# A change to a kernel

A Trainium2 kernel in Tile for eight cores. Each change is traced through the code before it is run; then its result is given, and at the end why.

## The inputs

From the reference program:

~~~python
kernel_name = 'mk_seq_postln_d1_jaxref_r4_8599d7'
~~~

The reference program's inputs, by name, type and shape, before any split over the cores:

~~~text
L0_attn_x: bfloat16 [8, 1024, 256]
L0_attn_wq: bfloat16 [256, 64]
L0_attn_bq: bfloat16 [64]
L0_attn_wk: bfloat16 [256, 64]
L0_attn_bk: bfloat16 [64]
L0_attn_wv: bfloat16 [256, 64]
L0_attn_bv: bfloat16 [64]
L0_attn_wo: bfloat16 [64, 256]
L0_attn_bo: bfloat16 [256]
L0_ffn_wqkv: bfloat16 [2, 256, 1536]
L0_ffn_q_scale: bfloat16 [2, 64]
L0_ffn_k_scale: bfloat16 [2, 64]
L0_ffn_wo: bfloat16 [2, 512, 256]
L0_ffn_ln_g: bfloat16 [2, 256]
L0_ffn_ln_b: bfloat16 [2, 256]
L0_ffn_w1: bfloat16 [2, 256, 1364]
L0_ffn_b1: bfloat16 [2, 1364]
L0_ffn_w2: bfloat16 [2, 682, 256]
L0_ffn_b2: bfloat16 [2, 256]
~~~

## The kernel

This version passes the check below.

~~~python
import ml_dtypes
import numpy as np
from concourse import mybir
DT = mybir.dt
BF = DT.bfloat16
F32 = DT.float32
AF = mybir.ActivationFunctionType
ALU = mybir.AluOpType
T = 1024
E = 256
CH = [384, 384, 256]
NCH = len(CH)
T0 = [sum(CH[:c]) for c in range(NCH)]
C = max(CH)
NT = C // 128
HID = 682
HT = 6
NEG = -1e30
LNEXP = "natural_log_exp_and_others"
def input_shard_spec():
    return {"L0_attn_x": (("core_a", "core_b", "hbm"), None, None)}
def _consts():
    d = np.arange(0, 64, 2, dtype=np.float64)
    inv = 1.0 / 10000.0 ** (d / 64)
    t = np.arange(T, dtype=np.float64)
    fr = (t[:, None].astype(np.float32) * inv[None, :].astype(np.float32)).astype(np.float64)
    base = (d + 0.4 * 64) / (1.4 * 64)
    power = (t - T // 2) / 64.0
    sc = base[None, :] ** power[:, None]
    cos, sin = np.cos(fr), np.sin(fr)
    tabs = [cos * sc, sin * sc, cos / sc, sin / sc]
    tab = np.stack([np.tile(a.T, (4, 1)) for a in tabs], axis=1)
    tab = tab.reshape(128, 4 * T)
    p = np.arange(128)
    ident = np.eye(128)
    k = p % 64
    off = np.arange(64)
    mask_l = np.where(off[None, :] >= k[:, None], 0.0, NEG)
    mask_r = np.where(off[None, :] <= k[:, None], 0.0, NEG)
    ones_d = np.zeros((128, 32))
    ones_d[:64, :16] = 1
    ones_d[64:, 16:] = 1
    ones_s = np.zeros((128, 32))
    for h in range(4):
        ones_s[32 * h : 32 * h + 32, 8 * h : 8 * h + 8] = 1
    caus = np.where(np.arange(128)[None, :] >= p[:, None], 0.0, NEG)
    shift = (p[:, None] == np.arange(128)[None, :] - 1).astype(np.float64)
    carry = np.zeros((128, 128))
    carry[127, 0] = 1
    unshift = shift.T
    uncarry = carry.T
    misc = np.concatenate(
        [ident, mask_l, mask_r, ones_d, ones_s, caus, shift, carry, unshift, uncarry], axis=1
    )
    return tab.astype(ml_dtypes.bfloat16), misc.astype(ml_dtypes.bfloat16)
def kernel(tc, ins, outs):
    nc = tc.nc
    out = outs[0]
    V, A, G, PE = nc.vector, nc.scalar, nc.gpsimd, nc.tensor
    tab_np, misc_np = _consts()
    tab_d = nc.inline_tensor(tab_np)
    misc_d = nc.inline_tensor(misc_np)
    with (
        tc.sbuf_pool(name="cst", bufs=1) as cst,
        tc.sbuf_pool(name="wrk", bufs=2) as wrk,
        tc.psum_pool(name="ps", bufs=3) as psp,
    ):
        def mm(name):
            return psp.tile([128, 512], F32, name=name, tag="mm")
        x = ins["L0_attn_x"]
        xr = x[0, :, :].rearrange("(t p) e -> p t e", p=128)
        xn = wrk.tile([128, 8, E], BF, name="xn", tag="xn", bufs=1)
        n0 = CH[0] // 128
        misc = cst.tile([128, 960], BF, name="misc")
        nc.scalar.dma_start(out=misc[:], in_=misc_d[:, :])
        nc.sync.dma_start(out=xn[:, 0:n0, :], in_=xr[:, 0:n0, :])
        ident = misc[:, 0:128]
        mask2 = misc[:, 128:256].rearrange("p (s q) -> p s q", s=2)
        ones_d = misc[:, 256:288]
        ones_s = misc[:, 288:320]
        caus = misc[:, 320:448]
        shm, crm, ush, ucr = (misc[:, 448 + 128 * i : 576 + 128 * i] for i in range(4))
        wA = cst.tile([128, 2, 128], BF, name="wA")
        wB = cst.tile([128, 2, 128], BF, name="wB")
        wq_r = ins["L0_attn_wq"][:, :].rearrange("(k p) h -> p k h", p=128)
        wk_r = ins["L0_attn_wk"][:, :].rearrange("(k p) h -> p k h", p=128)
        nc.scalar.dma_start(out=wA[:, :, 0:64], in_=wq_r)
        nc.scalar.dma_start(out=wA[:, :, 64:128], in_=wk_r)
        wv0 = cst.tile([128, 2, 64], BF, name="wv0")
        nc.scalar.dma_start(out=wv0[:], in_=ins["L0_attn_wv"][:, :].rearrange("(k p) h -> p k h", p=128))
        bqk = cst.tile([128, 2], BF, name="bqk")
        bq, bk = ins["L0_attn_bq"], ins["L0_attn_bk"]
        nc.sync.dma_start(out=bqk[0:64, 0:1], in_=bq[:].unsqueeze(1))
        nc.sync.dma_start(out=bqk[64:128, 0:1], in_=bk[:].unsqueeze(1))
        nc.sync.dma_start(out=bqk[0:64, 1:2], in_=bk[:].unsqueeze(1))
        nc.sync.dma_start(out=bqk[64:128, 1:2], in_=bq[:].unsqueeze(1))
        nc.sync.dma_start(out=xn[:, n0:8, :], in_=xr[:, n0:8, :])
        V.tensor_copy(wB[:, :, 0:64], wA[:, :, 64:128])
        V.tensor_copy(wB[:, :, 64:128], wA[:, :, 0:64])
        bqf = cst.tile([128, 2], F32, name="bqf")
        V.tensor_copy(bqf[:], bqk[:])
        woa = cst.tile([65, 257], BF, name="woa")
        V.memset(woa[0:64, 256:257], 0.0)
        V.memset(woa[64:65, 256:257], 1.0)
        nc.sync.dma_start(out=woa[0:64, 0:256], in_=ins["L0_attn_wo"][:, :])
        bvp = cst.tile([64, 65], BF, name="bvp")
        V.memset(bvp[:], 0.0)
        nc.sync.dma_start(out=bvp[:, 64:65], in_=ins["L0_attn_bv"][:].unsqueeze(1))
        bo = cst.tile([65, 256], BF, name="bo")
        nc.sync.dma_start(out=bo[64:65, :], in_=ins["L0_attn_bo"][:].unsqueeze(0))
        wqkv, wqk, w1, w2, wo = [], [], [], [], []
        tab = cst.tile([128, 4, T], BF, name="tab")
        scb = cst.tile([128, 2, 4], BF, name="scb")
        b1b = cst.tile([128, 2, 2, HT], BF, name="b1b")
        G.memset(b1b[:], 0.0)
        lnb = cst.tile([128, 2, 2, 2], BF, name="lnb")
        wst = []
        def load_qkv(l):
            a = wrk.tile([128, 2, 1024], BF, name="wst", tag="wst", bufs=1)
            wr = ins["L0_ffn_wqkv"][l].rearrange("(k p) n -> p k n", p=128)
            nc.sync.dma_start(out=a[:], in_=wr[:, :, 0:1024])
            v = cst.tile([128, 2, 512], BF, name=f"wvl{l}")
            nc.sync.dma_start(out=v[:], in_=wr[:, :, 1024:1536])
            wqkv.append(v)
            b = cst.tile([128, 2, 2, 2, 2, 128], BF, name=f"wqk{l}")
            for qk in range(2):
                for j in range(2):
                    for kh in range(2):
                        src = a[:, kh, 512 * qk + 256 * j : 512 * qk + 256 * j + 256].rearrange("p (h a d) -> p a h d", h=4, a=2)
                        G.tensor_copy(b[:, kh, qk, j].rearrange("p a (h d) -> p a h d", h=4), src)
            wqk.append(b)
        def load_ffn(l):
            a = cst.tile([128, 4, E], BF, name=f"wo{l}")
            nc.sync.dma_start(out=a[:], in_=ins["L0_ffn_wo"][l].rearrange("(k p) n -> p k n", p=128))
            wo.append(a)
            a = cst.tile([128, 2, 2 * HID], BF, name=f"w1{l}")
            nc.sync.dma_start(out=a[:], in_=ins["L0_ffn_w1"][l].rearrange("(k p) n -> p k n", p=128))
            w1.append(a)
            a = cst.tile([128, 6, E], BF, name=f"w2{l}")
            nc.sync.dma_start(out=a[:, 0:5, :], in_=ins["L0_ffn_w2"][l, 0:640].rearrange("(k p) n -> p k n", p=128))
            nc.sync.dma_start(out=a[0:42, 5, :], in_=ins["L0_ffn_w2"][l, 640:682])
            nc.sync.dma_start(out=a[42:43, 5, :], in_=ins["L0_ffn_b2"][l].unsqueeze(0))
            w2.append(a)
        load_qkv(0)
        for g in range(4):
            for qk, nm in enumerate(("L0_ffn_q_scale", "L0_ffn_k_scale")):
                nc.sync.dma_start(
                    out=scb[32 * g : 32 * g + 32, qk, :],
                    in_=ins[nm][:, :].flatten().rearrange("(g d) -> d g", d=32),
                )
        nc.sync.dma_start(out=tab[:], in_=tab_d[:, :].rearrange("p (a t) -> p a t", a=4))
        for l in range(2):
            for ag in range(2):
                o = ag * HID
                nc.sync.dma_start(
                    out=b1b[:, l, ag, 0:5],
                    in_=ins["L0_ffn_b1"][l, o : o + 640].rearrange("(i p) -> p i", p=128),
                )
                nc.sync.dma_start(
                    out=b1b[0:42, l, ag, 5:6], in_=ins["L0_ffn_b1"][l, o + 640 : o + 682].unsqueeze(1)
                )
            nc.sync.dma_start(out=lnb[:, l, 0, :], in_=ins["L0_ffn_ln_g"][l].rearrange("(k p) -> p k", p=128))
            nc.sync.dma_start(out=lnb[:, l, 1, :], in_=ins["L0_ffn_ln_b"][l].rearrange("(k p) -> p k", p=128))
        load_ffn(0)
        load_qkv(1)
        load_ffn(1)
        scf = cst.tile([128, 2, 4], F32, name="scf")
        nscf = cst.tile([128, 2, 4], F32, name="nscf")
        b1f = cst.tile([128, 2, 2, HT], F32, name="b1f")
        lnf = cst.tile([128, 2, 2, 2], F32, name="lnf")
        def small_scales():
            G.tensor_copy(scf[:], scb[:])
            G.tensor_scalar(out=nscf[:], in0=scb[:], scalar1=-1.0, scalar2=None, op0=ALU.mult)
        def small_biases():
            G.tensor_copy(b1f[:], b1b[:])
            G.tensor_copy(lnf[:], lnb[:])
        nhalf = cst.tile([128, 4], F32, name="nhalf")
        V.memset(nhalf[:], -0.5)
        lnr_b = cst.tile([128, 1], F32, name="lnr_b")
        V.memset(lnr_b[:], 0.5 * 17 * float(np.log(2.0)))
        def ln_stats(src, name):
            st = wrk.tile([128, 4, 6], F32, name="st", tag="st")
            mv = wrk.tile([128, 4, 2], F32, name="mv", tag="mv")
            rs = wrk.tile([128, 4], F32, name="rs", tag="rs")
            n = len(src)
            for i, s in enumerate(src):
                V.bn_stats(out=st[:, i, :], in_=s)
                V.bn_aggr(out=mv[:, i, :], in_=st[:, i, :])
            ve = wrk.tile([128, 4], F32, name="ve", tag="ve")
            V.tensor_scalar(out=ve[:, 0:n], in0=mv[:, 0:n, 1], scalar1=1e-5, scalar2=None, op0=ALU.add)
            G.tensor_tensor(out=rs[:, 0:n], in0=ve[:, 0:n], in1=nhalf[:, 0:n], op=ALU.pow)
            return mv, rs
        A.preload_act_table_set(LNEXP)
        X1 = [cst.tile([128, CH[c] // 128, E], BF, name=f"X1_{c}") for c in range(NCH)]
        S = [cst.tile([128, CH[c] // 128, E], BF, name=f"S_{c}") for c in range(NCH)]
        tail = cst.tile([1, NCH, 128], BF, name="tail")
        xT = wrk.tile([128, 2, T], BF, name="xT", tag="xT", bufs=1)
        qkA = cst.tile([128, T], BF, name="qkA")
        qkB = cst.tile([128, T], BF, name="qkB")
        v1 = cst.tile([128, 8, 65], BF, name="v1")
        V.memset(v1[:, :, 64:65], 1.0)
        def l0_bias():
            pb = mm("pb")
            PE.matmul(pb[0:65, 0:256], lhsT=bvp[:], rhs=woa[0:64, 0:256], start=True, stop=True)
            V.tensor_tensor(out=woa[64:65, 0:256], in0=pb[64:65, 0:256], in1=bo[64:65, :], op=ALU.add)
        def l0_proj(c):
            n, t0 = CH[c], T0[c]
            nt, i0 = n // 128, t0 // 128
            for kh in range(2):
                pt = psp.tile([128, 4, 128], BF, name="pt", tag="mm")
                for i in range(nt):
                    PE.transpose(pt[:, i, :], xn[:, i0 + i, 128 * kh : 128 * kh + 128], ident)
                V.tensor_copy(xT[:, kh, t0 : t0 + n], pt[:, 0:nt, :].rearrange("p a b -> p (a b)"))
            for w, dst, bi in ((wA, qkA, 0), (wB, qkB, 1)):
                pq = mm("pq")
                for kh in range(2):
                    PE.matmul(pq[:, 0:n], lhsT=w[:, kh, :], rhs=xT[:, kh, t0 : t0 + n], start=kh == 0, stop=kh == 1)
                A.activation(dst[:, t0 : t0 + n], pq[:, 0:n], AF.Identity, bias=bqf[:, bi : bi + 1])
            yield
            pv = mm("pv")
            for i in range(nt):
                for kh in range(2):
                    PE.matmul(
                        pv[:, 64 * i : 64 * i + 64],
                        lhsT=xT[:, kh, t0 + 128 * i : t0 + 128 * i + 128],
                        rhs=wv0[:, kh, :],
                        start=kh == 0,
                        stop=kh == 1,
                    )
            V.tensor_copy(v1[:, i0 : i0 + nt, 0:64], pv[:, 0 : 64 * nt].rearrange("p (a b) -> p a b", a=nt))
            yield
        def l0_attn(c):
            C, t0 = CH[c], T0[c]
            nt, i0 = C // 128, t0 // 128
            zp = psp.tile([128, 512], F32, name="zp", tag="o", bufs=2)
            nk = i0 + nt
            pend = None
            def av(kt, pp, n):
                PE.matmul(zp[0:65, C - n : C], lhsT=v1[:, kt, :], rhs=pp[:, 0:n], start=kt == 0, stop=kt == nk - 1)
            for kt in range(nk):
                q0 = max(128 * kt, t0)
                n = t0 + C - q0
                sp = mm("sp")
                ks = slice(128 * kt, 128 * kt + 128)
                qs = slice(q0, q0 + n)
                diag = q0 == 128 * kt
                if kt % 2 == 0:
                    PE.matmul(sp[:, 0:n], lhsT=qkB[0:64, ks], rhs=qkA[0:64, qs], start=True, stop=not diag)
                else:
                    PE.matmul(sp[:, 0:n], lhsT=qkA[64:128, ks], rhs=qkB[64:128, qs], start=True, stop=not diag)
                if diag:
                    PE.matmul(sp[:, 0:128], lhsT=ident, rhs=caus, start=False, stop=True)
                pp = wrk.tile([128, 512], BF, name="pp", tag="pp", bufs=4)
                A.activation(pp[:, 0:n], sp[:, 0:n], AF.Exp, scale=0.125)
                if pend is not None:
                    av(*pend)
                pend = (kt, pp, n)
                yield
            av(*pend)
            zs = wrk.tile([65, C], BF, name="zs", tag="zs")
            V.tensor_copy(zs[:], zp[0:65, 0:C])
            us = wrk.tile([128, NT, E], BF, name="us", tag="us", bufs=1)
            rd = wrk.tile([128, 4], F32, name="rd0", tag="rd0")
            for i in range(nt):
                yp = mm("yp")
                PE.matmul(yp[:, 0:257], lhsT=zs[:, 128 * i : 128 * i + 128], rhs=woa[:], start=True, stop=True)
                V.reciprocal(rd[:, i : i + 1], yp[:, 256:257])
                V.scalar_tensor_tensor(
                    out=us[:, i, :], in0=yp[:, 0:256], scalar=rd[:, i : i + 1], in1=xn[:, i0 + i, :],
                    op0=ALU.mult, op1=ALU.add,
                )
            yield
            mv, rs = ln_stats([us[:, i, :] for i in range(nt)], "l0")
            for i in range(nt):
                V.tensor_scalar(
                    out=X1[c][:, i, :], in0=us[:, i, :], scalar1=mv[:, i, 0:1], scalar2=rs[:, i : i + 1],
                    op0=ALU.subtract, op1=ALU.mult,
                )
            G.tensor_copy(S[c][:, :, 0:128], X1[c][:, :, 0:128])
            sh = mm("sh")
            for i in range(nt):
                k = i0 + i
                prev = X1[c][:, i - 1, 128:256] if i else (X1[c - 1][:, CH[c - 1] // 128 - 1, 128:256] if c else None)
                o = sh[:, 128 * i : 128 * i + 128]
                PE.matmul(o, lhsT=shm, rhs=X1[c][:, i, 128:256], start=True, stop=prev is None)
                if prev is not None:
                    PE.matmul(o, lhsT=crm, rhs=prev, start=False, stop=True)
            A.activation(S[c][:, :, 128:256], sh[:, 0:C].rearrange("p (a b) -> p a b", b=128), AF.Copy)
            tl = mm("tl")
            PE.matmul(tl[0:1, 0:128], lhsT=ident[:, 127:128], rhs=X1[c][:, nt - 1, 128:256], start=True, stop=True)
            V.tensor_copy(tail[:, c, :], tl[0:1, 0:128])
            yield
        def make_tabs(l, c):
            res = []
            ts = slice(T0[c], T0[c] + CH[c])
            for qk in range(2):
                ct = wrk.tile([128, 2, CH[c]], BF, name=f"ct{qk}", tag=f"ct{qk}", bufs=2)
                st = wrk.tile([128, 2, CH[c]], BF, name=f"st{qk}", tag=f"st{qk}", bufs=2)
                for h in range(2):
                    V.tensor_scalar(out=ct[:, h, :], in0=tab[:, 2 * qk, ts], scalar1=scf[:, qk, 2 * l + h : 2 * l + h + 1], scalar2=None, op0=ALU.mult)
                    sg = scf if h == 0 else nscf
                    V.tensor_scalar(out=st[:, h, :], in0=tab[:, 2 * qk + 1, ts], scalar1=sg[:, qk, 2 * l + h : 2 * l + h + 1], scalar2=None, op0=ALU.mult)
                res.append((ct, st))
            return res
        KR = [[None] * NCH for _ in range(2)]
        QR = [[None] * NCH for _ in range(2)]
        VV = [[None] * NCH for _ in range(2)]
        OT = [[None] * NCH for _ in range(2)]
        GA = [[None] * NCH for _ in range(2)]
        def transpose_in(src, dst, nt, evac):
            for kh in range(2):
                pt = psp.tile([128, 4, 128], BF, name="pt", tag="mm")
                for i in range(nt):
                    PE.transpose(pt[:, i, :], src[:, i, 128 * kh : 128 * kh + 128], ident)
                evac(dst[:, kh, :], pt[:, 0:nt, :].rearrange("p a b -> p (a b)"), kh)
        def proj(l, c):
            C = CH[c]
            hT = wrk.tile([128, 2, C], BF, name="hT", tag="hT", bufs=3)
            transpose_in(S[c], hT, C // 128, lambda o, i, kh: V.tensor_copy(o, i))
            tabs = make_tabs(l, c)
            yield
            raws = []
            ssq = mm("ssq")
            for qk in range(2):
                raw = wrk.tile([128, 2, 2, C], BF, name="raw", tag="raw", bufs=2)
                sq = wrk.tile([128, 2, 2, C], BF, name="sq", tag="sq", bufs=2)
                for j in range(2):
                    for half in range(2):
                        pq = mm("pq")
                        for kh in range(2):
                            PE.matmul(pq[:, 0:C], lhsT=wqk[l][:, kh, qk, j, half, :], rhs=hT[:, kh, :], start=kh == 0, stop=kh == 1)
                        A.activation(raw[:, j, half, :], pq[:, 0:C], AF.Copy)
                    G.tensor_tensor(out=sq[:, j], in0=raw[:, j], in1=raw[:, j], op=ALU.mult)
                    yield
                raws.append((raw, sq))
            vv = wrk.tile([128, C // 64, 256], BF, name="vv", tag="vv", bufs=3)
            for tp in range(C // 128):
                pv = mm("pv")
                for ti in range(2):
                    t = 2 * tp + ti
                    for kh in range(2):
                        for j in range(2):
                            PE.matmul(
                                pv[64 * j : 64 * j + 64, 256 * ti : 256 * ti + 256],
                                lhsT=hT[:, kh, 64 * t : 64 * t + 64],
                                rhs=wqkv[l][:, kh, 256 * j : 256 * j + 256],
                                start=kh == 0, stop=kh == 1, tile_position=(0, 64 * j),
                            )
                A.activation(vv[:, 2 * tp : 2 * tp + 2, :], pv[:].rearrange("p (a b) -> p a b", a=2), AF.Copy)
                if tp % 2 == 0:
                    yield
            VV[l][c] = vv
            for half in range(2):
                for qk in range(2):
                    for j in range(2):
                        g = 2 * qk + j
                        PE.matmul(ssq[32 * g : 32 * g + 32, 0:C], lhsT=ones_s, rhs=raws[qk][1][:, j, half, :], start=half == 0, stop=half == 1, tile_position=(0, 32 * g))
            sqc = wrk.tile([128, C], F32, name="sqc", tag="sqc", bufs=1)
            V.tensor_scalar(out=sqc[:], in0=ssq[:, 0:C], scalar1=1e-24, scalar2=None, op0=ALU.max)
            lnq = wrk.tile([128, C], F32, name="lnq", tag="lnq", bufs=1)
            A.activation(lnq[:], sqc[:], AF.Ln, scale=float(2.0**17))
            rq = wrk.tile([128, C], BF, name="rq", tag="rq")
            A.activation(rq[:], lnq[:], AF.Exp, scale=-0.5, bias=lnr_b[:])
            yield
            rbs = []
            for qk in range(2):
                rb = wrk.tile([128, 2, C], BF, name="rb", tag="rb")
                for j in range(2):
                    g = 2 * qk + j
                    src = rq[32 * g : 32 * g + 32, :].rearrange("(h r) t -> h r t", r=8)[:, 0:1, :].to_broadcast([4, 32, C])
                    nc.sync.dma_start(out=rb[:, j, :], in_=src)
                rbs.append(rb)
            for qk in range(2):
                ct, st = tabs[qk]
                raw = raws[qk][0]
                t1 = wrk.tile([128, 2, 2, C], BF, name="t1", tag="t1", bufs=1)
                t2 = wrk.tile([128, 2, 2, C], BF, name="t2", tag="t2", bufs=1)
                V.tensor_tensor(out=t1[:], in0=raw[:], in1=ct[:].unsqueeze(1).to_broadcast([128, 2, 2, C]), op=ALU.mult)
                V.tensor_tensor(out=t2[:], in0=raw[:], in1=st[:].unsqueeze(1).to_broadcast([128, 2, 2, C]), op=ALU.mult)
                V.tensor_tensor(out=t1[:, :, 0, :], in0=t1[:, :, 0, :], in1=t2[:, :, 1, :], op=ALU.add)
                V.tensor_tensor(out=t1[:, :, 1, :], in0=t1[:, :, 1, :], in1=t2[:, :, 0, :], op=ALU.add)
                fr = wrk.tile([128, 2, 2, C], BF, name=f"fr{qk}", tag=f"fr{qk}", bufs=2 + qk)
                V.tensor_tensor(out=fr[:], in0=t1[:], in1=rbs[qk][:].unsqueeze(2).to_broadcast([128, 2, 2, C]), op=ALU.mult)
                (QR if qk == 0 else KR)[l][c] = fr
                yield
        WH = {}
        for c in range(NCH):
            for i in range(CH[c] // 64):
                WH[T0[c] // 64 + i] = (c, i)
        def attend(l, c):
            C, t0 = CH[c], T0[c]
            ot = wrk.tile([128, 4, C + 1], BF, name="ot", tag="ot", bufs=3)
            if c == 0:
                G.memset(ot[:, :, 0:1], 0.0)
            else:
                G.tensor_copy(ot[:, :, 0:1], OT[l][c - 1][:, :, CH[c - 1] : CH[c - 1] + 1])
            OT[l][c] = ot
            tiles = list(range(max(0, t0 // 64 - 2), (t0 + C) // 64))
            steps = [tiles[i : i + 2] for i in range(0, len(tiles), 2)]
            for rp in range(2):
                ox = psp.tile([128, 512], F32, name="ox", tag="o", bufs=2)
                oy = psp.tile([128, 512], F32, name="oy", tag="o", bufs=2)
                dps = psp.tile([128, 512], F32, name="dps", tag="d", bufs=1)
                started = set()
                def scores(st):
                    rng = []
                    for t in st:
                        q0 = max(64 * t, t0)
                        q1 = min(64 * t + 192, t0 + C)
                        rng.append((t, q0, q1, q0 - 64 * t))
                    lt = [ti for ti, (t, q0, q1, o) in enumerate(rng) if o == 0]
                    rt = [ti for ti, (t, q0, q1, o) in enumerate(rng) if q1 == 64 * t + 192]
                    sps = [psp.tile([128, 512], F32, name="sps", tag="s", bufs=2) for _ in range(2)]
                    for sp in sps:
                        v = sp[:, 0:384].rearrange("p (t s q) -> p t s q", t=2, s=3)
                        if lt == rt:
                            PE.matmul(
                                v[:, lt[0] : lt[-1] + 1, 0:3:2, :], lhsT=ident,
                                rhs=mask2.unsqueeze(1).to_broadcast([128, len(lt), 2, 64]),
                                start=True, stop=False, skip_group_check=True,
                            )
                        else:
                            first = True
                            for tls, sd in ((lt, 0), (rt, 1)):
                                if tls:
                                    PE.matmul(
                                        v[:, tls[0] : tls[-1] + 1, 2 * sd, :], lhsT=ident,
                                        rhs=mask2[:, sd, :].unsqueeze(1).to_broadcast([128, len(tls), 64]),
                                        start=first, stop=False, skip_group_check=True,
                                    )
                                    first = False
                    for ti, (t, q0, q1, o) in enumerate(rng):
                        n = q1 - q0
                        kc, tl = WH[t]
                        kr = KR[l][kc]
                        for half in range(2):
                            for rj in ((0, 0), (1, 1), (0, 1), (1, 0)):
                                r = 2 * rp + rj[0]
                                j = rj[1]
                                PE.matmul(
                                    sps[rj[0]][64 * j : 64 * j + 64, 192 * ti + o : 192 * ti + o + n],
                                    lhsT=kr[32 * r : 32 * r + 32, j, half, 64 * tl : 64 * tl + 64],
                                    rhs=QR[l][c][32 * r : 32 * r + 32, j, half, q0 - t0 : q1 - t0],
                                    start=False, stop=half == 1 and ti == len(rng) - 1, tile_position=(32 * r, 64 * j),
                                    skip_group_check=True,
                                )
                    pts = []
                    for ri in range(2):
                        p = wrk.tile([128, 2, 192], BF, name="p", tag="p", bufs=6)
                        pf = p[:].rearrange("p a b -> p (a b)")
                        if all(q1 - q0 == 192 for _, q0, q1, _ in rng):
                            A.activation(pf, sps[ri][:, 0:384], AF.Exp, scale=8.0)
                        else:
                            for ti, (t, q0, q1, o) in enumerate(rng):
                                s = slice(192 * ti + o, 192 * ti + o + q1 - q0)
                                A.activation(pf[:, s], sps[ri][:, s], AF.Exp, scale=8.0)
                        pts.append(p)
                    return rng, pts
                def values(rng, pts, last):
                    for ti, (t, q0, q1, o) in enumerate(rng):
                        n = q1 - q0
                        fin_t = last and ti == len(rng) - 1
                        kc, tl = WH[t]
                        vv = VV[l][kc]
                        for ri, j, op in ((0, 0, ox), (1, 1, oy), (0, 1, oy), (1, 0, ox)):
                            r = 2 * rp + ri
                            PE.matmul(
                                op[64 * ri : 64 * ri + 64, q0 - t0 : q1 - t0],
                                lhsT=vv[64 * j : 64 * j + 64, tl, 64 * r : 64 * r + 64],
                                rhs=pts[ri][64 * j : 64 * j + 64, ti, o : o + n],
                                start=(ri, j) not in started, stop=fin_t, tile_position=(64 * j, 64 * ri),
                                skip_group_check=True,
                            )
                            started.add((ri, j))
                    for ti, (t, q0, q1, o) in enumerate(rng):
                        fin_t = last and ti == len(rng) - 1
                        for ri in range(2):
                            PE.matmul(
                                dps[32 * ri : 32 * ri + 32, q0 - t0 : q1 - t0],
                                lhsT=ones_d, rhs=pts[ri][:, ti, o : o + q1 - q0],
                                start=("d", ri) not in started, stop=fin_t, tile_position=(0, 32 * ri),
                                skip_group_check=True,
                            )
                            started.add(("d", ri))
                pend = None
                for st in steps:
                    cur = scores(st)
                    if pend is not None:
                        values(*pend, False)
                    pend = cur
                    yield
                values(*pend, True)
                ld = wrk.tile([64, C], F32, name="ld", tag="ld", bufs=1)
                A.activation(ld[:], dps[0:64, 0:C], AF.Ln)
                rd = wrk.tile([64, C], BF, name="rd", tag="rd")
                A.activation(rd[:], ld[:], AF.Exp, scale=-1.0)
                rdb = wrk.tile([128, 2, C], BF, name="rdb", tag="rdb")
                for j, op in ((0, ox), (1, oy)):
                    src = rd[:].rearrange("(h r) t -> h r t", r=32)[:, 16 * j : 16 * j + 1, :].to_broadcast([2, 64, C])
                    nc.sync.dma_start(out=rdb[:, j, :], in_=src)
                    V.tensor_tensor(out=ot[:, 2 * j + rp, 1 : C + 1], in0=op[:, 0:C], in1=rdb[:, j, :], op=ALU.mult)
                yield
        def residual(c, pair, lhs_rhs):
            py = mm("py")
            for k, i in enumerate(pair):
                PE.matmul(py[:, 256 * k : 256 * k + 256], lhsT=ident, rhs=S[c][:, i, :], start=True, stop=False, skip_group_check=True)
                for half in range(2):
                    o = 128 * i + 1 - half
                    ops = lhs_rhs(o, half)
                    for p, (lhs, rhs) in enumerate(ops):
                        PE.matmul(
                            py[:, 256 * k + 128 * half : 256 * k + 128 * half + 128], lhsT=lhs, rhs=rhs,
                            start=False, stop=p == len(ops) - 1, skip_group_check=True,
                        )
            n = len(pair)
            A.activation(
                S[c][:, pair[0] : pair[0] + n, :], py[:, 0 : 256 * n].rearrange("p (a b) -> p a b", a=n), AF.Copy
            )
        def pairs(c):
            nt = CH[c] // 128
            return [list(range(i, min(i + 2, nt))) for i in range(0, nt, 2)]
        def wo_res(l, c):
            ot = OT[l][c]
            tail_add(c, l, ot, wo[l], [128] * 4)
            for pair in pairs(c):
                residual(c, pair, lambda o, half: [
                    (ot[:, p, o : o + 128], wo[l][:, p, 128 * half : 128 * half + 128]) for p in range(4)
                ])
                yield
        KP = [128] * 5 + [HID - 640]
        def ffn1(l, c):
            C = CH[c]
            nt = C // 128
            mv, rs = ln_stats([S[c][:, i, :] for i in range(nt)], "f")
            hn = wrk.tile([128, nt, E], BF, name="hn", tag="hn", bufs=1)
            for i in range(nt):
                V.tensor_scalar(
                    out=hn[:, i, :], in0=S[c][:, i, :], scalar1=mv[:, i, 0:1], scalar2=rs[:, i : i + 1],
                    op0=ALU.subtract, op1=ALU.mult,
                )
            hT = wrk.tile([128, 2, C], BF, name="hT", tag="hT", bufs=3)
            transpose_in(
                hn, hT, nt,
                lambda o, i, kh: V.tensor_scalar(
                    out=o, in0=i, scalar1=lnf[:, l, 0, kh : kh + 1], scalar2=lnf[:, l, 1, kh : kh + 1],
                    op0=ALU.mult, op1=ALU.add,
                ),
            )
            ga = wrk.tile([128, HT, C + 1], BF, name="ga", tag="ga", bufs=3)
            G.memset(ga[32:64, 5, :], 1.0)
            if c == 0:
                G.memset(ga[:, :, 0:1], 0.0)
            else:
                G.tensor_copy(ga[:, 0:5, 0:1], GA[l][c - 1][:, 0:5, CH[c - 1] : CH[c - 1] + 1])
                G.tensor_copy(ga[0:43, 5, 0:1], GA[l][c - 1][0:43, 5, CH[c - 1] : CH[c - 1] + 1])
            GA[l][c] = ga
            yield
            def up(dst, o, i, m):
                for kh in range(2):
                    PE.matmul(
                        dst[0:m, 0:C], lhsT=w1[l][:, kh, o + 128 * i : o + 128 * i + m], rhs=hT[:, kh, :],
                        start=kh == 0, stop=kh == 1,
                    )
            gls = []
            for i in range(HT):
                m = KP[i]
                pg = mm("pg")
                up(pg, HID, i, m)
                gl = wrk.tile([128, C], BF, name="gl", tag="gl", bufs=HT)
                A.activation(gl[0:m, :], pg[0:m, 0:C], AF.Gelu, bias=b1f[0:m, l, 1, i : i + 1])
                gls.append(gl)
            A.preload_act_table_set(LNEXP)
            yield
            for i in range(HT):
                m = KP[i]
                pa = mm("pa")
                up(pa, 0, i, m)
                V.scalar_tensor_tensor(
                    out=ga[0:m, i, 1 : C + 1], in0=pa[0:m, 0:C], scalar=b1f[0:m, l, 0, i : i + 1], in1=gls[i][0:m, :],
                    op0=ALU.add, op1=ALU.mult,
                )
                if i % 2:
                    yield
        def gk(p):
            return 128 if p < 5 else HID - 640 + 1
        def ffn2(c):
            ga = GA[0][c]
            tail_add(c, 0, ga, w2[0], [gk(p) for p in range(HT)])
            for pair in pairs(c):
                residual(c, pair, lambda o, half: [
                    (ga[0 : gk(p), p, o : o + 128], w2[0][0 : gk(p), p, 128 * half : 128 * half + 128]) for p in range(HT)
                ])
                yield
        def tail_add(c, l, src, w, npart):
            C = CH[c]
            py = mm("pyt")
            n = len(npart)
            for p, m in enumerate(npart):
                PE.matmul(py[0:1, 0:128], lhsT=src[0:m, p, C : C + 1], rhs=w[0:m, p, 128:256], start=p == 0, stop=p == n - 1)
            V.tensor_tensor(out=tail[:, c, :], in0=tail[:, c, :], in1=py[0:1, 0:128], op=ALU.add)
        every = []
        def last_tile(c, i):
            nt = CH[c] // 128
            ga = GA[1][c]
            py = mm("py")
            PE.matmul(py[:, 0:256], lhsT=ident, rhs=X1[c][:, i, :], start=True, stop=False, skip_group_check=True)
            PE.matmul(py[:, 0:128], lhsT=ident, rhs=S[c][:, i, 0:128], start=False, stop=False, skip_group_check=True)
            PE.matmul(py[:, 128:256], lhsT=ush, rhs=S[c][:, i, 128:256], start=False, stop=False, skip_group_check=True)
            if i + 1 < nt:
                PE.matmul(py[:, 128:256], lhsT=ucr, rhs=S[c][:, i + 1, 128:256], start=False, stop=False, skip_group_check=True)
            else:
                PE.matmul(py[:, 128:256], lhsT=ucr[0:1, :], rhs=tail[:, c, :], start=False, stop=False, skip_group_check=True)
            for p in range(HT):
                PE.matmul(
                    py[:, 0:256], lhsT=ga[0 : gk(p), p, 128 * i + 1 : 128 * i + 129], rhs=w2[1][0 : gk(p), p, :],
                    start=False, stop=p == HT - 1, skip_group_check=True,
                )
            st = wrk.tile([128, 6], F32, name="fst", tag="fst")
            mv = wrk.tile([128, 2], F32, name="fmv", tag="fmv")
            ve = wrk.tile([128, 1], F32, name="fve", tag="fve")
            rs = wrk.tile([128, 1], F32, name="frs", tag="frs")
            V.bn_stats(out=st[:], in_=py[:, 0:256])
            V.bn_aggr(out=mv[:], in_=st[:])
            V.tensor_scalar(out=ve[:], in0=mv[:, 1:2], scalar1=1e-5, scalar2=None, op0=ALU.add)
            G.tensor_tensor(out=rs[:], in0=ve[:], in1=nhalf[:, 0:1], op=ALU.pow)
            mine = wrk.tile([128, E], BF, name="mine", tag="mine", bufs=4)
            V.tensor_scalar(
                out=mine[:], in0=py[:, 0:256], scalar1=mv[:, 0:1], scalar2=rs[:], op0=ALU.subtract, op1=ALU.mult
            )
            return mine
        def ffn_out(cc, c, sem):
            for i in range(CH[c] // 128):
                mine = last_tile(c, i)
                ev = every[T0[c] // 128 + i]
                cc.remote_dma_broadcast_einops(ev[:], mine[:], remote_sem=sem, repeat="R p f -> S p R f")
                yield
        def put(cc, c, sem):
            idx = [T0[c] // 128 + i for i in range(CH[c] // 128)]
            cc.wait_inc(sem, 16 * len(idx), acquire=[every[k][:] for k in idx])
            for k in idx:
                nc.sync.dma_start(out=out[:, 128 * k : 128 * k + 128, :].rearrange("r p e -> p r e"), in_=every[k][:])
        def chain(*gens):
            for g in gens:
                yield from g
        def merge(items):
            live = [[g, n, 0] for g, n in items]
            while live:
                it = min(live, key=lambda e: (e[2] + 0.5) / e[1])
                try:
                    next(it[0])
                    it[2] += 1
                except StopIteration:
                    live.remove(it)
        def stage(k, c, cc):
            if k == 0:
                return chain(l0_proj(c), l0_attn(c)), 4 + (T0[c] + CH[c]) // 128
            l = (k - 1) // 3
            k = (k - 1) % 3
            if k == 0:
                return proj(l, c), 10
            if k == 1:
                return chain(attend(l, c), wo_res(l, c)), 12
            if l == 0:
                return chain(ffn1(0, c), ffn2(c)), 7
            return chain(ffn1(1, c), ffn_out(cc, c, sems[c])), 8
        def slot(n, cc=None):
            merge([stage(n - c, c, cc) for c in range(NCH) if 0 <= n - c < 7])
        with tc.manual_schedule(engines={mybir.EngineType.Activation}):
            l0_bias()
            small_scales()
            for n in range(6):
                slot(n)
                if n == 1:
                    small_biases()
            ev_tags = ["xn", "xT", "wst"] + [f"ev{k}" for k in range(3, 8)]
            for k in range(8):
                every.append(wrk.tile([128, 8, E], BF, name="every", tag=ev_tags[k], bufs=1))
            with tc.collective(replica_groups=[list(range(8))], shared_outs=[e[:] for e in every], sems=NCH) as cc:
                sems = list(cc.sems)
                for n in range(6, 7 + NCH - 1):
                    slot(n, cc)
                for c in range(NCH):
                    put(cc, c, sems[c])
~~~

## The check

Each version is built for the chip and then run in the instruction-level simulator with its race detector on. The run must end, and the outputs must be finite and agree with the reference within bounds. A version can fail by a data race, a semaphore race, a deadlock, NaN or inf, wrong values, a read of memory that it has not written, or a refusal by the build. The simulator fills memory that was never written with NaN and refuses most reads of bytes that still belong to an earlier tile. Tile gives a tile its slot at its first write; tiles of one tag take their slots in the order in which the code first writes them, while other ready work may be reordered; a deadlock over slots is found when the kernel is built.

## Change 1, to the kernel above

~~~diff
--- before.py
+++ after.py
@@ -665,7 +665,7 @@
             return chain(ffn1(1, c), ffn_out(cc, c, sems[c])), 8
         def slot(n, cc=None):
             merge([stage(n - c, c, cc) for c in range(NCH) if 0 <= n - c < 7])
-        with tc.manual_schedule(engines={mybir.EngineType.Activation}):
+        with tc.manual_schedule(engines={mybir.EngineType.Activation,mybir.EngineType.PE}):
             l0_bias()
             small_scales()
             for n in range(6):
~~~

### Trace

1. The diff has one hunk. `engines={mybir.EngineType.Activation}` becomes `engines={mybir.EngineType.Activation,mybir.EngineType.PE}`. No tile, shape, operand or semaphore is edited. The change touches the order of every TensorE instruction inside the block, and so the slots that PE writes take: tags `mm` (3), `o` (2), `d` (1), `s` (2), which fill the 8 PSUM banks.

2. Legality: `EngineType.Activation` is already used from `mybir`, and the only new name is the PE member of that enum. The body of `manual_schedule` is not printed. Its evident reading is that a listed engine keeps the order in which the code issues its instructions. No new byte is read or written, so NaN and stale reads have no new source.

3. Does tag `mm` survive written order on PE? `ssq = mm("ssq")` comes early in `proj`, but its first write is the matmul loop after `VV[l][c] = vv`. It is read by `V.tensor_scalar(out=sqc[:]...` in the same segment, with no yield between. `pt`, `pq`, `pv`, `sp`, `yp`, `sh`, `tl` and `py` are also written and drained within one segment. A fourth tile waits only for reads of an earlier one, so `mm` closes.

4. Tag `s`: `scores` writes two `sps` and its `A.activation(... AF.Exp, scale=8.0)` drains both before `yield`. Tag `d`: one `dps` per `rp`, read by the `Ln` before the next `rp`. Both are fine in written order.

5. Tag `o` holds `zp`, `ox` and `oy` across yields. Can three be live? Slot n=2 merges stage 2 of c=0 (`attend(0,0)`, weight 12), stage 1 of c=1 (`proj`, weight 10) and stage 0 of c=2 (`l0_proj`, `l0_attn`, weight 4+1024//128=12). At equal keys `min` takes c=0 first, so attend trip k precedes l0 trip k.

6. Trips of attend: 6 tiles give 3 steps. For rp=0, trip 1 scores, trip 2 writes `ox`,`oy`, trip 3 continues, and trip 4 runs `values(*pend, True)` and the multiplies that drain them. For rp=1, trip 5 scores, trip 6 writes the new `ox`,`oy`, and trip 8 drains them. Trip 9 is `wo_res`.

7. Trips of l0 for c=2: trips 1 and 2 are the projections. nk=6+2=8, so trip 3 is kt=0, trip 4 is kt=1 with the first `av`, which writes `zp`, and trip 10 is kt=7. Trip 11 does the last `av` and `V.tensor_copy(zs[:], zp[0:65, 0:C])`, which frees `zp`.

8. Slots by hand: after attend trip 4 both slots are free. L0 trip 4 gives `zp` one of them. Attend trip 6 gives rp=1's `ox` the other, and its second matmul, `(1, 1, oy)`, needs a third. It must wait for `zp` or that `ox` to be freed.

9. Who frees them? `ox` needs the remaining `values`, which stand behind that `oy` matmul on PE. `zp` needs `av` for kt up to 7 from l0 trips 6 to 11, all after attend trip 6 in code order. With PE free, those `av` matmuls could pass the blocked one. With PE held to written order they cannot, so the wait closes on itself.

10. Can the passing version pin down the meaning of the call? Taken literally, Activation has a similar cycle: the `AF.Copy` of `residual` in attend trip 9 needs `ot` from `oy`, while the exps of kt=6 and 7 come later. That version passes, so the builder's order may be looser than strict, or some unseen rule applies. This leaves real doubt about step 9. The Trainium skill does not say how the call orders instructions.

11. Races: PE matmuls start and complete in program order by the Trainium skill's TensorE page, and no dependency was removed. Groups sharing a bank keep their written `start` order, so values gain no new hazard.

12. Weighing: the only fault found is the three-tile demand on two `o` slots in slot 2, certain if PE follows the written order, and it would appear while the kernel is built. The doubt of step 10 is what could let it pass. The forecast is a deadlock.

Verdict before the run: it deadlocks (chance of passing: 35 in 100).

### Result

The version deadlocked.

~~~text
concourse.bass_interp.DeadlockException: Deadlock detected!
Tile ga_2845 (needed by I-2846, InstMemset from kernel.py::550) is waiting for a slot of tag 'ga' (without tag= or offset=, a tile's tag is its name) of pool 'wrk' (bufs=3); all of that tag's slots are held by ga_1145, ga_1761, ga_2298.
Tile every_2755 (needed by I-2764, InstRemoteDMABroadcastHostgenTriggerAnt from kernel.py::678) is waiting for a slot of tag 'xn' of pool 'wrk' (bufs=1); all of that tag's slots are held by xn_105.
Tile ct1_1728 (needed by I-1730, InstTensorScalarPtr from kernel.py::300) is waiting for a slot of tag 'ct1' (without tag= or offset=, a tile's tag is its name) of pool 'wrk' (bufs=2); all of that tag's slots are held by ct1_1112, ct1_615.
Tile ct0_2264 (needed by I-2266, InstTensorScalarPtr from kernel.py::300) is waiting for a slot of tag 'ct0' (without tag= or offset=, a tile's tag is its name) of pool 'wrk' (bufs=2); all of that tag's slots are held by ct0_1106, ct0_1722.
Tile st0_2265 (needed by I-2267, InstTensorScalarPtr from kernel.py::302) is waiting for a slot of tag 'st0' (without tag= or offset=, a tile's tag is its name) of pool 'wrk' (bufs=2); all of that tag's slots are held by st0_1107, st0_1723.
Tile t1_1036 (needed by I-1038, InstTensorTensor from kernel.py::378) is waiting for a slot of tag 't1' (without tag= or offset=, a tile's tag is its name) of pool 'wrk' (bufs=1); all of that tag's slots are held by t1_1015.
Tile oy_765 (needed by I-830, InstMatmult from kernel.py::467) is waiting for a slot of tag 'o' of pool 'ps' (bufs=2); all of that tag's slots are held by ox_764, zp_713.
Tile st1_2271 (needed by I-2273, InstTensorScalarPtr from kernel.py::302) is waiting for a slot of tag 'st1' (without tag= or offset=, a tile's tag is its name) of pool 'wrk' (bufs=2); all of that tag's slots are held by st1_1113, st1_1729.
If the tiles on a line above must be live at the same time, raise bufs= for their tag or give some of them another tag.
[cut]
~~~

## Trying a fix

Steps 8 and 9 found it: oy_765, needed by matmul I-830, waits on tag 'o' (bufs=2), held by ox_764 and zp_713. The repair here takes zp off 'o'; PSUM is full, so zp borrows one of the three 'mm' banks.

~~~diff
--- before.py
+++ after.py
@@ -233,5 +233,5 @@
             C, t0 = CH[c], T0[c]
             nt, i0 = C // 128, t0 // 128
-            zp = psp.tile([128, 512], F32, name="zp", tag="o", bufs=2)
+            zp = mm("zp")
             nk = i0 + nt
             pend = None
~~~

Only one attend runs per slot, so its ox and oy now have both 'o' slots. At most one zp is live, leaving two 'mm' slots for tiles written and drained within one segment, so code order closes. The total stays at eight banks. The new risk is zp's long life inside 'mm', should slots be handed out as a ring rather than from a free pool; a hidden second cycle is possible but none was found. Chance of passing: 87 in 100.

The patched version passed the check.

The run confirms that moving `zp` to tag `mm` cures the deadlock with both engines still listed; nothing was run on a chip. It also speaks against the ring that the try feared: while `zp` of c=2 is live, the scores of kt=2 to 7 alone write six more `mm` tiles, so a ring of three slots would have made one of them wait for `zp`, whose last `av` stands behind it on PE. The patch gives up one of the three `mm` banks while `zp` is live. Giving `zp` a tag of its own with `bufs=1` and lowering the pool's `bufs=3` to 2 would fit the same eight banks, but was not run.

## Why change 1 failed

The rule that decides the case: when an engine keeps written order, a first write that waits for a slot also holds back every later instruction of that engine, so whatever frees the slot must not stand behind it. That reading of a listed engine comes from the call's name and the two runs, not from a skill page.

Before the change PE was free. Likely rp=1's `ox` finished alone, was multiplied into `ot` and handed its slot to `oy`, while tag `p` with `bufs=6` held the probability tiles.

On a chip. The build stops while the instructions are being ordered, so no program exists and nothing reaches a chip.

The trace in hindsight. Step 8 decided it, and step 9 closed the cycle; the trip counts recount correctly.

Step 10 is false where it says "Activation has a similar cycle". With PE free, the `ox` matmuls of rp=1 need no `oy`. `ox` can finish, be read by its multiply and free its slot, and `oy` takes that slot while `zp` is still held. So the `AF.Copy` of `residual` need not wait for the exps of kt=6 and 7, and the Activation order holds no cycle there. That path is read from the code; no run isolated it.

Step 2 guessed the meaning of the unprinted `manual_schedule`. The deadlock bears the guess out for PE, and the patched version, which still lists PE and moves only `zp`, agrees with it. The pass also agrees with step 3's account that the other `mm` tiles are drained within their segments.

To carry over. When an engine is added to a fixed-order list, walk its instructions in written order across merged stages and count live tiles per tag: a first write that needs one slot too many blocks the later instructions that would free one.
